# Tensor-engine idle time filled: the first key/value unit of context block 1 issued around the global-maximum chain, and warm-up matmuls placed before the expert loop

A Trainium2 kernel in raw Bass, reviewed for correctness before it was run.

## The reference

~~~python
import numpy as np
import jax
import jax.numpy as jnp
def _softmax(x, axis=-1):
    return jax.nn.softmax(x, axis=axis)
def _gelu(x):
    return jax.nn.gelu(x, approximate=True)
def _silu(x):
    return jax.nn.silu(x)
def _sigmoid(x):
    return jax.nn.sigmoid(x)
def _layernorm(x, axis=-1, eps=1e-05):
    m = jnp.mean(x, axis=axis, keepdims=True)
    v = jnp.var(x, axis=axis, keepdims=True)
    return (x - m) / jnp.sqrt(v + eps)
def _scatter_add(tgt, idx, src, axis=0):
    return tgt.at[idx].add(src)
def _segment_sum(src, seg, n):
    return jax.ops.segment_sum(src, seg, n)
kernel_name = 'mk_perceiver_d1_seqx_r2_4c6a2c'
def setup_inputs(seed: int=0):
    np.random.seed(seed)
    _w = jnp.asarray
    def _rec_inputs():
        import jax
        import jax.numpy as jnp
        _rk = jax.random.key(seed)
        x = -0.0003929 + 0.9999 * jax.random.normal(jax.random.fold_in(_rk, 1), (2, 512, 512), jnp.float32)
        _lenS = 512 - jax.random.randint(jax.random.fold_in(_rk, 7), (2,), 0, max(1, 512 // 4) + 1, jnp.int32)
        _lenS2 = 8192 - jax.random.randint(jax.random.fold_in(_rk, 8), (2,), 0, max(1, 8192 // 4) + 1, jnp.int32)
        _ctx_768P = jax.random.normal(jax.random.fold_in(_rk, 11), (2, 16, 384), jnp.float32)
        _ctx_768c = jax.random.dirichlet(jax.random.fold_in(_rk, 511), 0.3 * jnp.ones((16,), jnp.float32), (2, 8192))
        _ctx_768t = jnp.einsum('bsk,bkd->bsd', _ctx_768c, _ctx_768P)
        _ctx_768t = _ctx_768t * jax.lax.rsqrt(jnp.mean(jnp.square(_ctx_768t)) + 1e-12) * 0.953939
        ctx_768 = 0.00095986 + 0.999812 * (_ctx_768t + 0.3 * jax.random.normal(jax.random.fold_in(_rk, 611), (2, 8192, 384), jnp.float32))
        _validS = jnp.arange(512)[None, :] < _lenS[:, None]
        _validS2 = jnp.arange(8192)[None, :] < _lenS2[:, None]
        _causal = jnp.tril(jnp.ones((512, 512), dtype=bool))
        mask_BxS2_bf1 = jnp.ones((2, 8192), dtype=bool)
        return (x, ctx_768, mask_BxS2_bf1)
    x, ctx_768, mask_BxS2_bf1 = _rec_inputs()
    def _L0_xattn_setup():
        import jax, jax.numpy as jnp
        import numpy as np
        DIM = 512
        CTX_DIM = 384
        HEADS = 16
        key = jax.random.key(seed)
        ks = jax.random.split(key, 7)
        B, N, M = (4, 2048, 128)
        x = jax.random.normal(ks[0], (B, N, DIM), dtype=jnp.float32)
        context = jax.random.normal(ks[1], (B, M, CTX_DIM), dtype=jnp.float32)
        context_mask = jnp.ones((B, M), dtype=bool)
        s_d = 1.0 / np.sqrt(DIM)
        s_c = 1.0 / np.sqrt(CTX_DIM)
        Wq = jax.random.normal(ks[2], (DIM, DIM), dtype=jnp.float32) * s_d
        Wk = jax.random.normal(ks[3], (CTX_DIM, DIM), dtype=jnp.float32) * s_c
        Wv = jax.random.normal(ks[4], (CTX_DIM, DIM), dtype=jnp.float32) * s_c
        Wo = jax.random.normal(ks[5], (DIM, DIM), dtype=jnp.float32) * s_d
        return {'x': x, 'context': context, 'context_mask': context_mask, 'Wq': Wq, 'Wk': Wk, 'Wv': Wv, 'Wo': Wo}
    _L0_xattn_all = _L0_xattn_setup()
    _L0_xattn_in = {k: v for k, v in _L0_xattn_all.items() if k in ('Wq', 'Wk', 'Wv', 'Wo')}
    del _L0_xattn_all
    def _L0_attn_setup():
        import jax, jax.numpy as jnp
        import numpy as np
        import math
        D_MODEL = 512
        N_HEAD = 16
        HEAD_DIM = D_MODEL // N_HEAD
        def _split_heads(t):
            B, S, _ = t.shape
            return t.reshape(B, S, N_HEAD, HEAD_DIM).transpose(0, 2, 1, 3)
        key = jax.random.key(seed)
        ks = jax.random.split(key, 9)
        B, S = (2, 1024)
        x = jax.random.normal(ks[0], (B, S, D_MODEL), dtype=jnp.float32)
        w = lambda k, std: jax.random.normal(k, (D_MODEL, D_MODEL), dtype=jnp.float32) * std
        return {'x': x, 'Wq_amp': w(ks[1], 0.02), 'Wk_amp': w(ks[2], 0.02), 'Wq_phi': w(ks[3], 0.005), 'Wk_phi': w(ks[4], 0.005), 'Wv': w(ks[5], 0.02), 'Wo': w(ks[6], 0.02), 'score_log_scale': jnp.zeros((N_HEAD,), dtype=jnp.float32)}
    _L0_attn_all = _L0_attn_setup()
    _L0_attn_in = {k: v for k, v in _L0_attn_all.items() if k in ('Wq_amp', 'Wk_amp', 'Wq_phi', 'Wk_phi', 'Wv', 'Wo', 'score_log_scale')}
    del _L0_attn_all
    def _L0_ffn_setup():
        import jax, jax.numpy as jnp
        import numpy as np
        E = 16
        K = 2
        LOAD = 1.0
        def _dispatch(xb, pb, cap):
            T, C = xb.shape
            top_k_probs, ei = jax.lax.top_k(pb, K)
            flat = ei.swapaxes(0, 1).ravel()
            one_hot = jax.nn.one_hot(flat, E, dtype=jnp.int32)
            pos = jnp.cumsum(one_hot, axis=0) * one_hot
            pos = pos.reshape(K, T, E).swapaxes(0, 1)
            pos = jnp.max(pos, axis=-1) - 1
            ei2 = flat.reshape(K, T).swapaxes(0, 1)
            xr = jnp.repeat(xb, K, axis=0)
            buf = jnp.zeros((E, cap, C), xb.dtype)
            buf = buf.at[ei2.ravel(), pos.ravel()].set(xr, mode='drop')
            return (top_k_probs, pos, ei2, buf)
        def _collect(eo_b, ei_b, pos_b, tk_b):
            out = eo_b[ei_b, pos_b]
            return jnp.sum(tk_b[..., None] * out, axis=1)
        key = jax.random.key(seed)
        k1, k2, k3, k4, k5 = jax.random.split(key, 5)
        B, T, C, H = (8, 2048, 512, 256)
        n_layer = 12
        x = jax.random.normal(k1, (B, T, C), dtype=jnp.float32)
        w_router = jax.random.normal(k2, (C, E), dtype=jnp.float32) * 0.02
        w_fc = jax.random.normal(k3, (E, C, H), dtype=jnp.float32) * 0.02
        w_gate = jax.random.normal(k4, (E, C, H), dtype=jnp.float32) * 0.02
        w_proj = jax.random.normal(k5, (E, H, C), dtype=jnp.float32) * (0.02 * (2 * n_layer) ** (-0.5))
        return {'x': x, 'w_router': w_router, 'w_fc': w_fc, 'w_gate': w_gate, 'w_proj': w_proj}
    _L0_ffn_all = _L0_ffn_setup()
    _L0_ffn_in = {k: v for k, v in _L0_ffn_all.items() if k in ('w_router', 'w_fc', 'w_gate', 'w_proj')}
    del _L0_ffn_all
    return {'x': x, 'ctx_768': ctx_768, 'mask_BxS2_bf1': mask_BxS2_bf1, 'L0_xattn_Wq': _L0_xattn_in['Wq'], 'L0_xattn_Wk': _L0_xattn_in['Wk'], 'L0_xattn_Wv': _L0_xattn_in['Wv'], 'L0_xattn_Wo': _L0_xattn_in['Wo'], 'L0_attn_Wq_amp': _L0_attn_in['Wq_amp'], 'L0_attn_Wk_amp': _L0_attn_in['Wk_amp'], 'L0_attn_Wq_phi': _L0_attn_in['Wq_phi'], 'L0_attn_Wk_phi': _L0_attn_in['Wk_phi'], 'L0_attn_Wv': _L0_attn_in['Wv'], 'L0_attn_Wo': _L0_attn_in['Wo'], 'L0_attn_score_log_scale': _L0_attn_in['score_log_scale'], 'L0_ffn_w_router': _L0_ffn_in['w_router'], 'L0_ffn_w_fc': _L0_ffn_in['w_fc'], 'L0_ffn_w_gate': _L0_ffn_in['w_gate'], 'L0_ffn_w_proj': _L0_ffn_in['w_proj']}
def reference(x, ctx_768, mask_BxS2_bf1, L0_xattn_Wq, L0_xattn_Wk, L0_xattn_Wv, L0_xattn_Wo, L0_attn_Wq_amp, L0_attn_Wk_amp, L0_attn_Wq_phi, L0_attn_Wk_phi, L0_attn_Wv, L0_attn_Wo, L0_attn_score_log_scale, L0_ffn_w_router, L0_ffn_w_fc, L0_ffn_w_gate, L0_ffn_w_proj):
    import jax
    import jax.numpy as jnp
    def _L0_xattn_ref(x, context, context_mask, Wq, Wk, Wv, Wo):
        import jax, jax.numpy as jnp
        import numpy as np
        DIM = 512
        CTX_DIM = 384
        HEADS = 16
        B, N, _ = x.shape
        M = context.shape[1]
        hd = DIM // HEADS
        scale = hd ** (-0.5)
        q = (x @ Wq).reshape(B, N, HEADS, hd).transpose(0, 2, 1, 3)
        k = (context @ Wk).reshape(B, M, HEADS, hd).transpose(0, 2, 1, 3)
        v = (context @ Wv).reshape(B, M, HEADS, hd).transpose(0, 2, 1, 3)
        scores = jnp.einsum('bhid,bhjd->bhij', q, k) * scale
        max_neg = -jnp.finfo(scores.dtype).max
        scores = jnp.where(context_mask[:, None, None, :], scores, max_neg)
        attn = jax.nn.softmax(scores, axis=-1)
        out = jnp.einsum('bhij,bhjd->bhid', attn, v)
        out = out.transpose(0, 2, 1, 3).reshape(B, N, DIM)
        return out @ Wo
    def _L0_attn_ref(x, Wq_amp, Wk_amp, Wq_phi, Wk_phi, Wv, Wo, score_log_scale):
        import jax, jax.numpy as jnp
        import numpy as np
        import math
        D_MODEL = 512
        N_HEAD = 16
        HEAD_DIM = D_MODEL // N_HEAD
        def _split_heads(t):
            B, S, _ = t.shape
            return t.reshape(B, S, N_HEAD, HEAD_DIM).transpose(0, 2, 1, 3)
        B, S, _ = x.shape
        eps = 1e-06
        q_amp = _split_heads(jax.nn.softplus(x @ Wq_amp.T))
        k_amp = _split_heads(jax.nn.softplus(x @ Wk_amp.T))
        q_phi = _split_heads(math.pi * jnp.tanh(x @ Wq_phi.T))
        k_phi = _split_heads(math.pi * jnp.tanh(x @ Wk_phi.T))
        q_amp = q_amp / jnp.sqrt(jnp.mean(q_amp * q_amp, axis=-1, keepdims=True) + eps)
        k_amp = k_amp / jnp.sqrt(jnp.mean(k_amp * k_amp, axis=-1, keepdims=True) + eps)
        q_cos = q_amp * jnp.cos(q_phi)
        q_sin = q_amp * jnp.sin(q_phi)
        k_cos = k_amp * jnp.cos(k_phi)
        k_sin = k_amp * jnp.sin(k_phi)
        scores = (jnp.einsum('bhqd,bhkd->bhqk', q_cos, k_cos) + jnp.einsum('bhqd,bhkd->bhqk', q_sin, k_sin)) / math.sqrt(HEAD_DIM)
        scores = scores * jnp.exp(score_log_scale)[None, :, None, None]
        mask = jnp.tril(jnp.ones((S, S), dtype=bool))
        scores = jnp.where(mask[None, None], scores, -jnp.inf)
        attn = jax.nn.softmax(scores, axis=-1)
        v = _split_heads(x @ Wv.T)
        out = jnp.einsum('bhqk,bhkd->bhqd', attn, v)
        out = out.transpose(0, 2, 1, 3).reshape(B, S, D_MODEL)
        return out @ Wo.T
    def _L0_ffn_ref(x, w_router, w_fc, w_gate, w_proj):
        import jax, jax.numpy as jnp
        import numpy as np
        E = 16
        K = 2
        LOAD = 1.0
        def _dispatch(xb, pb, cap):
            T, C = xb.shape
            top_k_probs, ei = jax.lax.top_k(pb, K)
            flat = ei.swapaxes(0, 1).ravel()
            one_hot = jax.nn.one_hot(flat, E, dtype=jnp.int32)
            pos = jnp.cumsum(one_hot, axis=0) * one_hot
            pos = pos.reshape(K, T, E).swapaxes(0, 1)
            pos = jnp.max(pos, axis=-1) - 1
            ei2 = flat.reshape(K, T).swapaxes(0, 1)
            xr = jnp.repeat(xb, K, axis=0)
            buf = jnp.zeros((E, cap, C), xb.dtype)
            buf = buf.at[ei2.ravel(), pos.ravel()].set(xr, mode='drop')
            return (top_k_probs, pos, ei2, buf)
        def _collect(eo_b, ei_b, pos_b, tk_b):
            out = eo_b[ei_b, pos_b]
            return jnp.sum(tk_b[..., None] * out, axis=1)
        B, T, C = x.shape
        cap = int(LOAD * K * max(1, T / E))
        g = jnp.einsum('btc,ce->bte', x, w_router)
        gate_probs = jax.nn.softmax(g, axis=-1)
        top_k_probs, positions, indices, expert_inputs = jax.vmap(lambda xb, pb: _dispatch(xb, pb, cap))(x, gate_probs)
        expert_inputs = jnp.swapaxes(expert_inputs, 0, 1).reshape(E, B * cap, C)
        gg = jnp.einsum('enc,ech->enh', expert_inputs, w_gate)
        h = jnp.einsum('enc,ech->enh', expert_inputs, w_fc)
        h = jax.nn.silu(gg) * h
        o = jnp.einsum('enh,ehc->enc', h, w_proj)
        expert_outputs = jnp.swapaxes(o.reshape(E, B, cap, C), 0, 1)
        y = jax.vmap(_collect)(expert_outputs, indices, positions, top_k_probs)
        return y
    x = x + _L0_xattn_ref(_layernorm(x, axis=-1), ctx_768, mask_BxS2_bf1, L0_xattn_Wq, L0_xattn_Wk, L0_xattn_Wv, L0_xattn_Wo)
    x = x + _L0_attn_ref(_layernorm(x, axis=-1), L0_attn_Wq_amp, L0_attn_Wk_amp, L0_attn_Wq_phi, L0_attn_Wk_phi, L0_attn_Wv, L0_attn_Wo, L0_attn_score_log_scale)
    x = x + _L0_ffn_ref(_layernorm(x, axis=-1), L0_ffn_w_router, L0_ffn_w_fc, L0_ffn_w_gate, L0_ffn_w_proj)
    return x
_drawn_inputs = setup_inputs
def setup_inputs(seed=0):
    import zlib
    import numpy as np
    out = dict(_drawn_inputs(seed))
    spreads = {'L0_attn_score_log_scale': (0.0, 0.8)}
    factors = {'L0_attn_Wq_amp': 8.0,
     'L0_attn_Wk_amp': 8.0,
     'L0_attn_Wq_phi': 8.0,
     'L0_attn_Wk_phi': 8.0,
     'L0_ffn_w_router': 8.0,
     'L0_ffn_w_fc': 8.0,
     'L0_ffn_w_gate': 8.0,
     'L0_ffn_w_proj': 8.0}
    for name, (base, spread) in spreads.items():
        noise = np.random.default_rng([zlib.crc32(name.encode()), seed]).standard_normal(out[name].shape)
        drawn = base * np.exp(spread * noise) if base else spread * noise
        out[name] = jnp.asarray(drawn.astype(out[name].dtype))
    for name, factor in factors.items():
        out[name] = (out[name] * factor).astype(out[name].dtype)
    return out
~~~

## The kernel before

This version passed the check below.

Parts that the change does not touch are left out, as marked.

~~~python
from contextlib import ExitStack
import concourse.bass as bass
from concourse import mybir
ALU = mybir.AluOpType
ACT = mybir.ActivationFunctionType
F32 = mybir.dt.float32
F16 = mybir.dt.float16
BF16 = mybir.dt.bfloat16
U32 = mybir.dt.uint32
U8 = mybir.dt.uint8
I32 = mybir.dt.int32
AX = mybir.AxisListType
PI = 3.141592653589793
WS = 64.0
CS = 16.0
KS = 16.0
ROOT = 32.0 ** 0.5
BOUND = 64.0
XS = 16.0
UNIT = 1.0 / (XS * WS)
HALVES = 2
SCORE = 1.0 / (KS * KS * ROOT)
BIG = 3.4028234663852886e38
FLAT = "p k n -> p (k n)"
STEPS = 512
PRODUCTS = [(c, wi, ci) for c in range(3) for wi, ci in ((0, 0), (0, 1), (1, 0))]
CHUNKS = [(c, xi, wi) for c in range(4) for xi, wi in ((0, 0), (0, 1), (1, 0))]
NW = 7
PARTS = ((0, 1), (1, 4), (4, 9), (9, 16))
# ... lines 30 to 43 left out
GENERAL = ("pe", "dve", "act", "d0", "d1", "d2", "d3", "d4")
def general_stages():
# ... lines 46 to 53 left out
    return stages, base
def general_path(A, S, sem, sb, ps, ident, xs, att, mv, rs, fx, wsm, xn2, xT2, t1):
    f = {k: sem(f"f_{k}") for k in GENERAL}
    (s_q, s_w, s_kv, s_m0, s_a0, s_m1, s_a1, s_o, s_b), total = general_stages()
# ... lines 58 to 93 left out
    def pe(e):
        begin(e, s_q, 0)
        for t in range(8):
# ... lines 97 to 99 left out
            for k in range(4):
                p = e.transpose(ps[:, t % 2, k * 128:k * 128 + 128], xn[:, t, k * 128:k * 128 + 128], ident[:])
            p.then_inc(f["pe"], 1)
        e.wait_ge(f["act"], s_q.at("act", 0, 10))
# ... lines 104 to 122 left out
        for z in (s_a0, s_a1):
            with e.Fori(0, 16) as i:
# ... lines 125 to 127 left out
                for t in range(4):
                    if t:
                        e.wait_ge(f["dve"], z.at("dve", i, 36 * t))
                    for k in range(16):
                        if k > 3:
                            e.wait_ge(f["dve"], z.at("dve", i, 36 * t + 2 * k - 6))
                        e.matmul(ps[:, k % 4, :], qh[:, t * 128:t * 128 + 128], kh[:, k, :], start=True,
                                 stop=True).then_inc(f["pe"], 1)
                    for k in range(16):
                        e.wait_ge(f["act"], z.at("act", i, 17 * t + 1 + (k - 1 if k > 1 else 0)))
                        for j in range(4):
                            p = e.transpose(ps[:, 4 + k % 2, j * 128:j * 128 + 128],
                                            sc[:, 512 * k + 128 * j:512 * k + 128 * j + 128], ident[:])
                        p.then_inc(f["pe"], 1)
                        e.wait_ge(f["act"], z.at("act", i, 17 * t + 2 + k))
# ... lines 143 to 151 left out
        for t in range(8):
            if t:
                e.wait_ge(f["dve" if t < 5 else "act"], s_o.at("dve" if t < 5 else "act", 0, t))
            for k in range(4):
                p = e.transpose(ps[:, 0, k * 128:k * 128 + 128], at[:, t, k * 128:k * 128 + 128], ident[:])
            p.then_inc(f["pe"], 1)
            if t < 4:
# ... lines 159 to 165 left out
        for k in range(4):
            p = e.transpose(ps[:, 0, k * 128:k * 128 + 128], xn2[:, 0, k * 128:k * 128 + 128], ident[:])
        p.then_inc(f["pe"], 1)
        e.wait_ge(f["act"], s_b.at("act", 0, 1))
# ... lines 170 to 318 left out
def bank_users():
    number, empties = {}, []
    def user(what, name, value):
        number[what] = len(empties)
        empties.append((name, value))
    def unit(kb, u):
        user((kb, u), *(("klo", 4 * kb + u + 1) if u < 4 else ("vev", 4 * kb + u - 3)))
    for u in range(8):
        unit(0, u)
    for i in range(STEPS):
        if i % 2 == 0 and i // 16 < 31:
            unit(i // 16 + 1, i % 16 // 2)
        if i in SIDE and SIDE[i][1]:
            user(SIDE[i], "okr", 4 + SIDE[i][2] + 1)
# ... lines 333 to 337 left out
SIDE = {246 + 4 * g: ("finish", 0, g) for g in range(4)}
SIDE |= {266 + 4 * t: ("project", 0, t) for t in range(4)}
SIDE |= {502 + 4 * g: ("finish", 1, g) for g in range(3)}
BANK_OF, EMPTIED = bank_users()
BESIDE = {what: i // 4 for i, what in SIDE.items() if what[1] == 0}
def beside_bank(what):
    return 4 + (BESIDE[what] + 1) % 2
MOMENTS = (298, 330, 362, 394)
ROOTED = 426
ON_PE = [i for i in range(STEPS - 16, STEPS) if i % 4 > 1]
def added(i):
    return i + 1 - sum(x <= i for x in ON_PE)
def self_order(kept):
# ... lines 351 to 423 left out
    def follow(f, step):
# ... lines 425 to 428 left out
        elif step == "rT":
            bank = 2 if f < 6 else 3
            out.append(("rT", f, bank, fill((bank,))))
            empty((bank,), "rC", f + 1)
        elif step == "rC":
            out.append(("rC", f, 2 if f < 6 else 3))
        elif step == "router":
            bank = 1 if f < 5 else 3
            out.append(("router", f, bank, fill((bank,))))
            empty((bank,), "lg", f + 2)
        elif step == "logit":
            out.append(("logit", f, 1 if f < 5 else 3))
# ... lines 441 to 573 left out
CHOSEN = (slice(0, 4), slice(4, 7), slice(7, 8))
def score_bank(p):
    return 0 if p >= 56 and p % 2 else 4
def turn_bank(j):
    return 2 if j >= 112 and j % 2 else 6
def before_in(bank, j):
    return next((x for x in range(j - 1, -1, -1) if bank(x) == bank(j)), None)
SEMS = """const
 wk wv x0 x1 wq late zero wo2
 c0 c1 qw0 qw1 qw2 qw3 qx0 qx1 qx2 qx3 kw0 kw1 kw2 kw3 kr0 kr1 kr2 kr3 ku0 ku1 ku2 ku3 ws
 pool dve act hi0 chi lo0 wsplit split var root norm n1 xt xTc qry qlo unit khi klo vev maxs max1 bias esl
 sc ex add av oac fin dnc dnx okr att prj x2 flagm flag
 xn turn xTh xTs whi wlo relu p01 abs amp p23 p4 sv ms mroot msr phi tabs sin cos polar qkT QT KT
 score nmx prob scale pT tcD tcA cut value aT wom x3 lvar lroot lstat xn3 rT rC rM lg
 e0 e1 e2 e3 e4 e5 e6
 lgs pexp ohb cum cumr dst ciu sct0 eT xeT up sgx hT dn oe os0 os1 y out
""".split()
def build(nc, A, out):
    ctx = ExitStack()
    with ctx:
        def sem(name):
            return ctx.enter_context(nc.semaphore(name))
        def sb(name, shape, dt, stack=ctx):
            return stack.enter_context(nc.sbuf_tensor(name, shape, dt))
        S = {n: sem(f"s_{n}") for n in SEMS}
        kscr = nc.dram_tensor("kscr", [2, 4, 128, 2, 512], F16).ap()
        qscr = nc.dram_tensor("qscr", [8, 128, 2, 512], F16).ap()
        xbuf = nc.dram_tensor("xbuf", [4096, 512], F32).ap()
        obuf = nc.dram_tensor("obuf", [2048, 512], F32).ap()
        fx = {"q": nc.dram_tensor("fq", [2, 512, 512], F32).ap(),
              "k": nc.dram_tensor("fk", [32, 512, 512], F32).ap(),
              "v": nc.dram_tensor("fv", [32, 4, 128, 512], F32).ap(),
              "o": nc.dram_tensor("fo", [2, 512, 512], F32).ap()}
        ps = ctx.enter_context(nc.psum_tensor("ps", [128, 8, 512], F32))
        ident = sb("ident", [128, 128], F32)
        ones = sb("ones", [128, 128], F32)
        identb = sb("identb", [128, 128], BF16)
# ... lines 611 to 678 left out
        KT = sb("KT", [128, 8, 640], F32, s3)
        wo2 = sb("wo2", [128, 4, 512], F32, s3)
        pr = sb("pr", [128, 4, 512], F32, s3)
        QT = sb("QT", [128, 3, 8, 128], F32, s3)
# ... lines 683 to 699 left out
        xhl = xT2[:].rearrange("p a n -> p (a n)").bitcast(F16).rearrange("p (a b n) -> p a b n", a=2, b=2)
        general = general_path(A, S, sem, sb, ps, ident, xs, att, mv, rs, fx, wsm, xn2, xT2, t1)
        s6 = ExitStack()
        wx = sb("wx", [128, 4, 3072], F32, s6)
# ... lines 704 to 710 left out
        begun, order = self_order(False)
        kept = self_order(True)[1]
        first = {what: [ev for ev in begun if ev[0] == what] for what in ("turn", "p01", "p23")}
        def weights(x):
# ... lines 715 to 733 left out
        def sp(e):
# ... lines 735 to 806 left out
            for i in range(STEPS):
# ... lines 808 to 813 left out
                if i == 496:
                    e.wait_ge(S["unit"], 256)
                    e.wait_ge(S["split"], 31)
                    for x in range(4):
# ... lines 818 to 825 left out
            choose(e, "sp")
            e.dma_start(wo2[:], A["wo2"].rearrange("(k p) n -> p k n", p=128)).then_inc(S["wo2"], 16)
            def expert_load(x):
                for w, n in zip(weights(x), ("gate", "fc", "proj")):
# ... lines 830 to 838 left out
            for x in range(5, NW):
                expert_load(x)
            e.wait_ge(S["sct0"], 256)
            for q, (lo, hi) in enumerate(PARTS):
                e.dma_start(xe[:, lo:hi, :],
# ... lines 844 to 854 left out
        def pool(e):
            d = Count()
            e.memset(ident[:], 0.0).then_inc(S["pool"], 1)
            e.wait_ge(S["pool"], d.up())
            e.memset(maskm[:], 0.0).then_inc(S["pool"], 1)
# ... lines 860 to 863 left out
            e.memset(onesb[:], 1.0)
            e.affine_select(out=ident[:], in_=ident[:], compare_op=ALU.not_equal, fill=1.0, base=0,
                            pattern=[[-1, 128]], channel_multiplier=1).then_inc(S["pool"], 1)
            e.wait_ge(S["pool"], d.up())
            e.tensor_copy(identb[:], ident[:])
            e.iota(iot[:, 0, :], pattern=[[1, 16]], base=0, channel_multiplier=0, allow_small_or_imprecise_dtypes=True)
            e.iota(iot[:, 1, :], pattern=[[1, 16]], base=-100, channel_multiplier=0,
                   allow_small_or_imprecise_dtypes=True)
            e.iota(tro[:].rearrange("p k t -> p (k t)"), pattern=[[128, 16]], base=2048, channel_multiplier=1, allow_small_or_imprecise_dtypes=True)
            e.affine_select(out=maskm[:], in_=maskm[:], compare_op=ALU.is_ge, fill=1e30, base=0,
                            pattern=[[-1, 128]], channel_multiplier=1)
# ... lines 875 to 886 left out
            def scatter(rows, t):
                e.indirect_dma_start(out=xbuf, out_offset=bass.IndirectOffsetOnAxis(ap=rows, axis=0),
                                     in_=xn3[:, t, :], in_offset=None).then_inc(S["sct0"], 16)
            e.wait_ge(S["dst"], 1)
            for k in range(2):
# ... lines 892 to 901 left out
                e.wait_ge(S[f"os{x}"], 128)
            for j in (0, 8, 1, 9, 2, 10, 3, 11, 4, 12, 5, 13, 6, 14, 7, 15):
                e.indirect_dma_start(out=og[:, j, :], out_offset=None, in_=obuf,
                                     in_offset=bass.IndirectOffsetOnAxis(ap=ciu[:, j // 8, j % 8:j % 8 + 1],
                                                                      axis=0)
                                     ).then_inc(G[j % 8], 16)
        G = [sem(f"s_g{t}") for t in range(8)]
        def pe(e):
            def bank(what):
                k = BANK_OF[what]
                if k > 1:
                    e.wait_ge(S[EMPTIED[k - 2][0]], EMPTIED[k - 2][1])
                return 6 + k % 2
            def beside(what):
                e.wait_ge(S["oac"], BESIDE[what])
                return beside_bank(what)
            def unit(kb, u, lo, hi, at):
                j = kb % 2
                if lo == 0:
                    e.wait_ge(S["lo0"] if kb == 0 else S["split"], 1 if kb == 0 else kb)
                    e.wait_ge(S["wsplit"], u // 4 + 1)
                for n in range(lo, hi):
                    c, wi, ci_ = PRODUCTS[n]
                    if u < 4:
                        p = e.matmul(ps[:, at, :], wk[:, wi, c, u * 128:u * 128 + 128], chl[:, j, ci_, c, :],
                                     start=n == 0, stop=n == 8)
                    else:
                        p = e.matmul(ps[:, at, :], chl[:, j, ci_, c, u * 128 - 512:u * 128 - 384], wv[:, wi, c, :],
                                     start=n == 0, stop=n == 8)
                if hi == 9:
                    p.then_inc(S["unit"], 1)
            def whole(u):
                unit(0, u, 0, 9, bank((0, u)))
            def turned(tiles):
                for t in tiles:
                    e.wait_ge(S["n1"], t + 1)
                    if t > 3:
                        e.wait_ge(S["xTc"], t - 3)
                    for k in range(4):
                        p = e.transpose(ps[:, t % 4, k * 128:k * 128 + 128], xn[:, t, k * 128:k * 128 + 128], ident[:])
                    p.then_inc(S["xt"], 1)
            def queries(b, g):
                i = 4 * b + g
                e.wait_ge(S["xTc"], 4 * b + 4)
                if i > 1:
                    e.wait_ge(S["qlo"], i - 1)
                for k in range(4):
                    p = e.matmul(ps[:, 4 + i % 2, :], wq[:, k, g * 128:g * 128 + 128], xT[:, k, 512 * b:512 * b + 512],
                                 start=k == 0, stop=k == 3)
                p.then_inc(S["qry"], 1)
            whole(0)
            whole(1)
            e.wait_ge(S["const"], 1)
            turned(range(4))
            e.wait_ge(S["wq"], 16)
            queries(0, 0)
            whole(2)
            queries(0, 1)
            whole(3)
            queries(0, 2)
            queries(0, 3)
            for u in range(4, 8):
                whole(u)
            turned(range(4, 8))
            e.wait_ge(S["xTc"], 8)
            for g in range(4):
                e.wait_ge(S[f"kr{g}"], 16)
                e.wait_ge(S[f"ku{g}"], 16)
                e.wait_ge(S[f"qx{g}"], 64)
                if g:
                    e.wait_ge(S["maxs"], g)
                for h in range(4):
                    p = e.matmul(ps[:, h, :], kst[:, 0, 4 * g + h, 0:128], qst[:, 4 * g + h, :], start=True, stop=True)
                p.then_inc(S["max1"], 1)
                queries(1, g)
            e.wait_ge(S["maxs"], 5)
            e.matmul(ps[0:1, 0, 0:128], mx[:, 4:5], ident[:], start=True, stop=True).then_inc(S["max1"], 1)
            e.wait_ge(S["maxs"], 6)
            e.matmul(ps[:, 0, 0:1], ones[0:1, :], mx[0:1, 5:6], start=True, stop=True).then_inc(S["max1"], 1)
            def finish(b, g):
                at = 6 + BANK_OF["finish", b, g] % 2 if b else beside(("finish", b, g))
                e.wait_ge(S["add"], added(256 * b + 240 + 4 * g + 3))
                for h in range(4):
                    p = e.matmul(ps[32 * h:32 * h + 32, at, :], ones[:, 0:32], dacc[:, 4 * g + h, :], start=b == 0,
                                 stop=True)
                p.then_inc(S["fin"], 1)
            def project(b, t, lo, hi, at):
                if lo == 0:
                    e.wait_ge(S["att"], 4 * b + 4)
                    e.wait_ge(S["late"], 48)
                for g in range(lo, hi):
                    p = e.matmul(ps[:, at, :], att[:, g, t * 128:t * 128 + 128], wo[:, g, :], start=g == 0,
                                 stop=g == 3)
                if hi == 4:
                    p.then_inc(S["prj"], 1)
            def values(i):
                kb, g, ch, n = i // 16, i // 4 % 4, i % 4, i // 4
                if ch == 0 and n > 1:
                    e.wait_ge(S["oac"], n - 1)
                    what, b, x = SIDE.get(4 * n - 2, ("", 1, 0))
                    if b == 0:
                        e.wait_ge(S["okr" if what == "finish" else "x2"], x + 1)
                e.wait_ge(S["ex"], 2 * i + 2)
                e.wait_ge(S["vev"], 4 * kb + ch + 1)
                for h in range(4):
                    c = (4 * g + h) * 32
                    p = e.matmul(ps[32 * h:32 * h + 32, 4 + n % 2, :], vt[:, kb % 2, ch, c:c + 32],
                                 pt[:, (2 * i + h // 2) % 6, h % 2, :], start=ch == 0, stop=ch == 3)
                if i in ON_PE:
                    at = bank(("finish", 1, g)) if ch == 2 else 6 + BANK_OF["finish", 1, g] % 2
                    for h in range(4):
                        p = e.matmul(ps[32 * h:32 * h + 32, at, :], ones[:, 0:32], pt[:, (2 * i + h // 2) % 6, h % 2, :],
                                     start=ch == 2, stop=False)
                p.then_inc(S["av"], 1)
            def self_piece(ev):
                what, t = ev[0], ev[1]
                if what in ("turn", "p01", "p23", "p4", "qkT", "wo", "woT", "rT", "router", "colsum", "score", "scoreT", "cum", "cumE", "pT"):
                    for name, value in ev[-1]:
                        e.wait_ge(S[name], value)
                if what == "turn":
                    if t == 0:
                        e.wait_ge(S["ex"], 2 * STEPS - 1)
                    e.wait_ge(S["xn"], t + 1)
                    for k in range(4):
                        p = e.transpose(ps[:, 0, k * 128:k * 128 + 128], xn2[:, t % 2, k * 128:k * 128 + 128], ident[:])
                    p.then_inc(S["turn"], 1)
                elif what in ("p01", "p23", "p4"):
                    part = ev[2]
                    w0, b0, parts = {"p01": (0, 0, 4), "p23": (2, 2, 4), "p4": (4, 1, 2)}[what]
                    n = part // 2
                    e.wait_ge(S["xTs"], t + 1)
                    if t == 0:
                        e.wait_ge(S["ws"], 80)
                        e.wait_ge(S["ex"], 2 * STEPS)
                    if t == HALVES and part % 2 == 0:
                        e.wait_ge(S["wlo"], 2 * (w0 + n) + 2)
                    if t < HALVES:
                        for k in range(2 * (part % 2), 2 * (part % 2) + 2):
                            p = e.matmul(ps[:, b0 + n, :], xT2[:, t % 2, k * 128:k * 128 + 128], wsm[:, w0 + n, k, :],
                                         start=k == 0, stop=k == 3)
                    else:
                        for m in range(6 * (part % 2), 6 * (part % 2) + 6):
                            c, xi, wi = CHUNKS[m]
                            p = e.matmul(ps[:, b0 + n, :], xhl[:, t % 2, xi, c * 128:c * 128 + 128], whl[w0 + n][:, wi, c, :],
                                         start=m == 0, stop=m == 11)
                    if part == parts - 1:
                        p.then_inc(S[what], 1)
                elif what == "qkT":
                    w, half = ev[2], ev[3]
                    e.wait_ge(S["polar"], 2 * t + w + 1)
                    for k in range(4):
                        c = (8 * w + 4 * half + k) * 128
                        p = e.transpose(ps[:, 2 + half, k * 128:k * 128 + 128], qc[:, c:c + 128], ident[:])
                    p.then_inc(S["qkT"], 1)
                elif what == "project":
                    project(t, ev[2], 0, 4, bank(("project", t, ev[2])))
                elif what == "score":
                    p, t, hp = t, t // 8, t % 8
# ... lines 1060 to 1065 left out
                    for h, k in ((h, k) for h in range(2) for k in range(qb + 1)):
                        c = 128 * ((4 * b + k) % 5)
                        e.matmul(ps[:, bk + h, 128 * k:128 * k + 128], QT[64 * h:64 * h + 64, t % 3, hp, :],
                                 KT[64 * h:64 * h + 64, hp, c:c + 128], start=True, stop=k < qb)
                    for h in range(2):
                        m = e.matmul(ps[:, bk + h, nk - 128:nk], identb[:], maskm[:], start=False, stop=True)
                    m.then_inc(S["score"], 1)
                elif what == "scoreT":
# ... lines 1074 to 1080 left out
                    for k in range(qb + 1):
                        for h in range(2):
                            c = 128 * ((4 * b + k) % 5)
                            m = e.matmul(ps[:, bk + h, 128 * k:128 * k + 128], KT[64 * h:64 * h + 64, hp, c:c + 128],
                                         QT[64 * h:64 * h + 64, t % 3, hp, :], start=True, stop=True)
                    m.then_inc(S["score"], 1)
                elif what == "valueT":
# ... lines 1088 to 1101 left out
                    for h4 in range(4):
                        p = e.matmul(ps[32 * h4:32 * h4 + 32, 6, g * 128:g * 128 + 128], ones[:, 0:32],
                                     keysum[:, u, h4, :] if qb else pT[:, u, h4, 0:128], start=True, stop=not alone)
                    for k in alone:
                        for h4 in range(4):
# ... lines 1107 to 1109 left out
                elif what == "woT":
                    e.wait_ge(S["aT"], 4 * t + ev[3])
                    e.wait_ge(S["wo2"], 16)
                    for k in range(ev[2], ev[3]):
                        p = e.matmul(ps[:, 3 if t < 7 else 4, :], aTs[t % 2][:, k * 128:k * 128 + 128], wo2[:, k, :],
                                     start=k == 0, stop=k == 3)
                    if ev[3] == 4:
                        p.then_inc(S["wom"], 1)
                elif what == "pT":
# ... lines 1119 to 1125 left out
                    for k in range(qb + 1):
                        p = e.transpose(ps[:, bank_, k * 128:k * 128 + 128], pr[:, j % 4, k * 128:k * 128 + 128], ident[:])
                    p.then_inc(S["pT"], 1)
                elif what == "value":
                    n, t, g, u = t, t // 4, t % 4, t % 2
                    qb, b = t % 4, t // 4
                    e.wait_ge(S["tcD"], 2 * n + 2)
                    e.wait_ge(S["tcA"], 2 * n + 2)
                    e.wait_ge(S["sv"], t + 1)
                    if t == 7:
                        e.wait_ge(S["aT"], 7 + g)
                    elif g == 0 and t:
                        e.wait_ge(S["aT"], t)
                    if n == 0:
                        e.wait_ge(S["x2"], 8)
                    for k in range(qb + 1):
                        for h4 in range(4):
                            c = (4 * g + h4) * 32
                            p = e.matmul(ps[32 * h4:32 * h4 + 32, 7, g * 128:g * 128 + 128], sv[:, (4 * b + k) % 5, c:c + 32],
                                         pT[:, u, h4, k * 128:k * 128 + 128], start=k == 0, stop=k == qb)
                    p.then_inc(S["value"], 1)
                elif what == "wo":
                    e.wait_ge(S["aT"], t + 1 if t < 7 else 8 + ev[2])
                    e.wait_ge(S["wo2"], 16)
                    for k in range(ev[2], ev[3]):
                        p = e.matmul(ps[:, 3 if t < 7 else 4, :], aT[:, k * 128:k * 128 + 128], wo2[:, k, :], start=k == 0,
                                     stop=k == 3)
                    if ev[3] == 4:
                        p.then_inc(S["wom"], 1)
                elif what == "rT":
                    e.wait_ge(S["x3"], t + 1)
                    for k in range(4):
                        p = e.transpose(ps[:, ev[2], k * 128:k * 128 + 128], xs[:, t, k * 128:k * 128 + 128], ident[:])
                    p.then_inc(S["rT"], 1)
                elif what == "colsum":
                    e.wait_ge(S["late"], 48)
                    for k in range(4):
                        p = e.matmul(ps[:, 1, 0:16], ones[:], wr[:, k, :], start=k == 0, stop=k == 3)
                    p.then_inc(S["rM"], 1)
                elif what == "router":
                    e.wait_ge(S["rC"], t + 1)
                    e.wait_ge(S["late"], 48)
                    for k in range(4):
                        p = e.matmul(ps[:, ev[2], 0:16], aR[:, k * 128:k * 128 + 128], wr[:, k, :], start=k == 0,
                                     stop=k == 3)
                    p.then_inc(S["rM"], 1)
                elif what == "cum":
                    b, bank_ = t, ev[2]
                    e.wait_ge(S["ohb"], 2 * b + 1)
                    for x in range(8):
                        for q in range(x + 1):
                            p = e.matmul(ps[:, bank_, 128 + 16 * x:144 + 16 * x], (trib if q == x else onesb)[:],
                                         ohb[:, q // 4, 4 * b + q % 4], start=q == 0, stop=q == x)
                    p.then_inc(S["cum"], 1)
                elif what == "cumE":
                    e.wait_ge(S["ohb"], 2)
                    for x in range(3):
                        for q in range(x + 1):
                            p = e.matmul(ps[:, 2, 128 + 16 * x:144 + 16 * x], (trib if q == x else onesb)[:],
                                         ohb[:, 0, 4 + q], start=q == 0, stop=q == x)
                    p.then_inc(S["cum"], 1)
            e.wait_ge(S["bias"], 1)
            for i in range(STEPS):
                b, kb, g, ch = i // 256, i // 16, i // 4 % 4, i % 4
                if ch == 0:
                    e.wait_ge(S[f"kr{g}"], 16 * (kb + 1))
                    e.wait_ge(S[f"ku{g}"], 16 * (kb + 1))
                    if kb % 16 == 0:
                        e.wait_ge(S[f"qx{g}"], 64 * (b + 1))
                for half in range(2):
                    if i:
                        e.wait_ge(S["ex"], 2 * i - 1 + half)
                    for h2 in range(2):
                        h = 4 * g + 2 * half + h2
                        p = e.matmul(ps[:, 2 * half + h2, :], kst[:, kb % 2, h, ch * 128:ch * 128 + 128],
                                     qst[:, h, :], start=True, stop=True)
                    p.then_inc(S["sc"], 1)
                    n = 2 * (i % 2) + half
                    what, b_, x = SIDE.get(i - i % 2, ("", 0, 0))
                    if n == 1 and what == "finish":
                        finish(b_, x)
                    if n < 3 and kb < 31:
                        u = i % 16 // 2
                        if n == 0:
                            at = bank((kb + 1, u))
                        unit(kb + 1, u, 3 * n, 3 * n + 3, at)
                    if what == "project":
                        if n == 0:
                            side = beside((what, b_, x))
                        project(b_, x, n, n + 1, side)
                if i % 2 and i < STEPS - 1:
                    if i > 1:
                        values(i - 2)
                    values(i - 1)
            values(STEPS - 3)
            self_piece(first["turn"][0])
            values(STEPS - 2)
            values(STEPS - 1)
            for ev in first["p01"][:2]:
                self_piece(ev)
            finish(1, 3)
            for ev in first["p01"][2:] + first["p23"][:1]:
                self_piece(ev)
            at = bank("flag")
            e.wait_ge(S["flagm"], 1)
            e.matmul(ps[0:1, at, 0:128], flg[:, 0:1], ident[:], start=True, stop=True).then_inc(S["flagm"], 1)
            for ev in first["p23"][1:]:
                self_piece(ev)
            def self_attention(pieces):
                for ev in pieces:
                    self_piece(ev)
            choose(e, "pe", self_attention)
            def e_turn(x):
                s = x % 2
                e.wait_ge(S[f"qx{next(q for q, (lo, hi) in enumerate(PARTS) if x < hi)}"], 128 + 16)
                if x > 1:
                    e.wait_ge(S["xeT"], x - 1)
                for k in range(4):
                    p = e.transpose(ps[:, s, k * 128:k * 128 + 128], xe[:, x, k * 128:k * 128 + 128], ident[:])
                p.then_inc(S["eT"], 1)
            def e_up(x):
                s, (wg, wf, wp) = x % 2, weights(x)
                e.wait_ge(S["xeT"], x + 1)
                e.wait_ge(S[f"e{x % NW}"], 48 * (x // NW + 1))
                if x > 1:
                    e.wait_ge(S["hT"], x - 1)
                for i in range(4):
                    src = (wg, wf)[i // 2]
                    for k in range(4):
                        p = e.matmul(ps[:, 2 + s, i * 128:i * 128 + 128], src[:, k, (i % 2) * 128:(i % 2) * 128 + 128],
                                     xeT[:, s, k * 128:k * 128 + 128], start=k == 0, stop=k == 3)
                p.then_inc(S["up"], 1)
            def e_down(x):
                s, (wg, wf, wp) = x % 2, weights(x)
                e.wait_ge(S["hT"], x + 1)
                if x > 1:
                    e.wait_ge(S["oe"], x - 1)
                for i in range(2):
                    p = e.matmul(ps[:, 6 + s, :], hT[:, s, i, :], wp[:, i, :], start=i == 0, stop=i == 1)
                p.then_inc(S["dn"], 1)
            e_turn(0)
            for x in range(16):
                if x < 15:
                    e_turn(x + 1)
                e_up(x)
                if x:
                    e_down(x - 1)
            e_down(15)
        def act(e):
            own = Count()
            def table(k):
                e.add_instruction(mybir.InstLoadActFuncSet(name=f"I-{nc.next_id()}", act_func_set_id=k, ins=[],
                                                           outs=[]))
            def root(dst, src, var, n, done):
                e.wait_ge(S[var], n)
                e.activation(dst, src, ACT.Ln).then_inc(S["act"], 1)
                e.wait_ge(S["act"], own.up())
                e.activation(dst, dst, ACT.Exp, scale=-0.5).then_inc(S[done], 1)
            def turned(tiles):
                for t in tiles:
                    e.wait_ge(S["xt"], t + 1)
                    e.activation(xT[:, :, t * 128:t * 128 + 128], ps[:, t % 4, :].rearrange("p (k n) -> p k n", k=4),
                                 ACT.Copy).then_inc(S["xTc"], 1)
            def evict(kb, u):
                j, at = kb % 2, 6 + BANK_OF[kb, u] % 2
                e.wait_ge(S["unit"], 8 * kb + u + 1)
                if u < 4:
                    if u > 1:
                        e.wait_ge(S[f"kw{u - 2}"], 16 * (kb + 1))
                    elif kb:
                        e.wait_ge(S[f"kw{u + 2}"], 16 * kb)
                    e.activation(khl[:, u % 2, 0], ps[:, at, :], ACT.Copy, scale=KS / (WS * CS)).then_inc(S["khi"], 1)
                else:
                    if kb > 1:
                        e.wait_ge(S["av"], 16 * (kb - 1))
                    e.activation(vt[:, j, u - 4, :], ps[:, at, :], ACT.Copy,
                                 scale=1.0 / (WS * CS)).then_inc(S["vev"], 1)
            table(6)
            e.wait_ge(S["c0"], 16)
            e.activation(chl[:, 0, 0].rearrange(FLAT), craw[:, 0].rearrange(FLAT), ACT.Copy,
                         scale=CS).then_inc(S["hi0"], 1)
            root(rs[:, 0:4], ve[:, 0:4], "var", 1, "root")
            evict(0, 0)
            evict(0, 1)
            turned(range(4))
            evict(0, 2)
            evict(0, 3)
            evict(0, 4)
            evict(0, 5)
            root(rs[:, 4:8], ve[:, 4:8], "var", 2, "root")
            evict(0, 6)
            evict(0, 7)
            turned(range(4, 8))
            def finish(f):
                e.wait_ge(S["dnc"], f + 1)
                e.activation(dn_[:, 1], dn_[:, 0], ACT.Ln).then_inc(S["act"], 1)
                e.wait_ge(S["act"], own.up())
                e.activation(dn_[:, 1], dn_[:, 1], ACT.Exp, scale=-1.0).then_inc(S["dnx"], 1)
            absolute = 0
            def self_piece(ev):
                what, t = ev[0], ev[1]
                nonlocal absolute
                i = t % 2
                if what == "copy":
                    e.wait_ge(S["turn"], t + 1)
                    if t > 1:
                        e.wait_ge(S["p4"], t - 1)
                    if t < HALVES:
                        e.activation(xT2[:, i, :], ps[:, 0, :], ACT.Copy).then_inc(S["xTs"], 1)
                    else:
                        e.activation(xhl[:, i, 0], ps[:, 0, :], ACT.Copy, scale=XS).then_inc(S["xTh"], 1)
                elif what == "high":
                    e.wait_ge(S["ws"], 80)
                    if t > 1:
                        e.wait_ge(S["wlo"], 2 * t - 2)
                        e.wait_ge(S["p01" if t < 4 else "p23"], 2)
# ... lines 1342 to 1434 left out
            for i in range(STEPS):
# ... lines 1436 to 1450 left out
                if i % 16 in (6, 8, 10) and kb < 30:
                    j, c = kb % 2, i % 16 // 2 - 3
                    e.wait_ge(S[f"c{j}"], 16 * (kb // 2 + 2))
                    e.wait_ge(S["unit"], 8 * kb + 8)
                    e.activation(chl[:, j, 0, c], craw[:, j, c], ACT.Copy, scale=CS).then_inc(S["chi"], 1)
                if i % 2 and kb < 31:
# ... lines 1457 to 1957 left out
def kernel(**inputs):
# ... lines 1959 to 1965 left out
    arrays = {
# ... lines 1967 to 1969 left out
        "wqa": c(a["L0_attn_Wq_amp"].T), "wka": c(a["L0_attn_Wk_amp"].T), "wqp": c(a["L0_attn_Wq_phi"].T),
        "wkp": c(a["L0_attn_Wk_phi"].T), "wv2": c(a["L0_attn_Wv"].T), "wo2": c(a["L0_attn_Wo"].T),
        "sls": c(a["L0_attn_score_log_scale"]), "router": c(a["L0_ffn_w_router"]), "fc": c(a["L0_ffn_w_fc"]),
        "gate": c(a["L0_ffn_w_gate"]), "proj": c(a["L0_ffn_w_proj"]),
    }
    nc = bacc.Bacc("TRN2", target_bir_lowering=False, num_devices=1)
    aps = {n: nc.dram_tensor(f"in_{n}", v.shape, mybir.dt.from_np(v.dtype), kind="ExternalInput").ap()
           for n, v in arrays.items()}
    y = nc.dram_tensor("out_y", (1024, 512), F32, kind="ExternalOutput").ap()
# ... lines 1979 to 1982 left out
~~~

## The change

The change keeps the tensor engine occupied in two places where it used to wait. Unit (1, 0) of the key/value projections is issued around the small matmuls that turn the score maximum into a bias, so steps 0 and 1 of the main loop no longer carry it. Before the expert phase, once 13 of the 16 row scatters have landed, four throwaway fp32 matmuls of `ident` against `wo2` run so that the array clock is up when the expert matmuls start. No result depends on the throwaway product.

~~~diff
--- before.py
+++ after.py
@@ -973,12 +973,15 @@
                 for h in range(4):
                     p = e.matmul(ps[:, h, :], kst[:, 0, 4 * g + h, 0:128], qst[:, 4 * g + h, :], start=True, stop=True)
                 p.then_inc(S["max1"], 1)
                 queries(1, g)
+            at = bank((1, 0))
+            unit(1, 0, 0, 6, at)
             e.wait_ge(S["maxs"], 5)
             e.matmul(ps[0:1, 0, 0:128], mx[:, 4:5], ident[:], start=True, stop=True).then_inc(S["max1"], 1)
             e.wait_ge(S["maxs"], 6)
             e.matmul(ps[:, 0, 0:1], ones[0:1, :], mx[0:1, 5:6], start=True, stop=True).then_inc(S["max1"], 1)
+            unit(1, 0, 6, 9, at)
             def finish(b, g):
                 at = 6 + BANK_OF["finish", b, g] % 2 if b else beside(("finish", b, g))
                 e.wait_ge(S["add"], added(256 * b + 240 + 4 * g + 3))
                 for h in range(4):
@@ -1203,9 +1206,9 @@
                     n = 2 * (i % 2) + half
                     what, b_, x = SIDE.get(i - i % 2, ("", 0, 0))
                     if n == 1 and what == "finish":
                         finish(b_, x)
-                    if n < 3 and kb < 31:
+                    if n < 3 and kb < 31 and i > 1:
                         u = i % 16 // 2
                         if n == 0:
                             at = bank((kb + 1, u))
                         unit(kb + 1, u, 3 * n, 3 * n + 3, at)
@@ -1262,8 +1265,13 @@
                     e.wait_ge(S["oe"], x - 1)
                 for i in range(2):
                     p = e.matmul(ps[:, 6 + s, :], hT[:, s, i, :], wp[:, i, :], start=i == 0, stop=i == 1)
                 p.then_inc(S["dn"], 1)
+            def keep_busy():
+                e.wait_ge(S["sct0"], 16 * 13)
+                for n in range(4):
+                    e.matmul(ps[:, 3, :], ident[:], wo2[:, n, :], start=True, stop=True)
+            keep_busy()
             e_turn(0)
             for x in range(16):
                 if x < 15:
                     e_turn(x + 1)
~~~

## The check

The check is the build for the chip, then a run in the instruction-level simulator with its race detector on. The run must end, and the outputs must be finite and agree with the reference within bounds. The ways it can end:

A. it passes
B. a data race: two accesses to the same memory (SBUF, PSUM or DRAM) that nothing orders, a PSUM bank conflict among them
C. a semaphore race: a wait that different increments can meet, or an increment or clear that is not ordered with a wait and can change what the wait sees
D. deadlock or hang: instructions wait on each other for ever, whether the build finds the cycle, the simulator stops, or the run times out
E. NaN or inf turns up in an output or on the way
F. wrong values: finite, but they differ from the reference by more than the check allows
G. a read of memory that was never written or still holds another tile's data, or an access out of bounds
H. the build refuses the kernel: no space, an operand or instruction that the hardware rules do not allow, or a check of the builder such as low-precision accumulation
I. the chip stops the program with an error

## The review, before the run

**Unit (1, 0), work and counts.** `unit(1, 0, 0, 6, at)` and `unit(1, 0, 6, 9, at)` cover products 0 to 8 once, with `start=n == 0` and `stop=n == 8` intact. The loop used to issue them at i=0 (n=0, 1) and i=1 (n=2). `i > 1` removes exactly those three thirds. `S["unit"]` still reaches 9 once, in PE order, and `evict(1, 0)` waits for 9. Safe.

**Its bank.** `BANK_OF[(1, 0)]` is 8, so `bank` waits for user 6, which is unit (0, 6): `vev` >= 3. It returns bank 6. The max-chain matmuls between the two parts write bank 0, `queries` uses banks 4 and 5, and scores use 0 to 3. No other start flag falls in bank 6 while the group is open. Safe.

**Its inputs.** `unit` still waits for `split` >= 1 and `wsplit` >= 1 before reading `chl[:, 1]`. The new risk is a cycle. PE now blocks on `split` before it issues the fifth and sixth `max1` increments. If the engine making split 1 first waits for `max1` 5 or for `bias`, nothing moves. Its producer is not shown. Block 1 is prepared outside the visible loop code, which handles block kb+2, so an early split is plausible but not proven.

**keep_busy, PSUM.** It writes bank 3. Earlier bank-3 readers include the router copies (f >= 6) and the logits (f >= 5). The last `cum` waits for `ohb` >= 3, which needs those reads, and it precedes keep_busy in PE order. `cumE` covers only k=0 of tiles 4 to 6, so probably 8 + 3 = 11 scatters can go before that `cum` is read. Waiting for 13 then implies its result was consumed. The next bank-3 user is `e_up(1)`, also on PE. Safe on that reading.

**keep_busy, semaphore.** `e.wait_ge(S["sct0"], 16 * 13)` is a partial count over 16 DMAs that may be in flight together. The Trainium skill's DMA page says an intermediate total does not identify which transfers landed. No scatter data is read here, but a strict semaphore check could object. Elsewhere the visible code waits for the full `sct0` count of 256.

**keep_busy, the operand.** This is the least trusted place. `wo2` belongs to stack `s3`, and `wx` is allocated later from a separate stack, `s6`. Bytes per partition:
- `KT`: 8·640·4 = 20480
- `wo2`: 4·512·4 = 8192
- `pr`: 8192
- `QT`: 3·8·128·4 = 12288

The sum is 49152. `wx` is 4·3072·4 = 49152, the same figure. That strongly suggests `wx` overlays these four buffers. On that layout `wo2` occupies bytes 20480 to 28672, and the 12288-byte slots 1 and 2 of `wx` both cut into it.

SP issues `for x in range(5, NW): expert_load(x)` before its own `sct0` wait. Before the change, `wo` and `woT` were the last readers of `wo2`, so the reuse could be ordered by `wom`.

keep_busy adds a PE read of `wo2[:, n, :]` after that point. PE waits only for `sct0`. The expert semaphores `e{x % NW}` are awaited later, in `e_up`, and nothing visible makes SP wait for keep_busy. The expert-weight DMA write and the PE read would then be unordered. If `xe` covers those bytes instead, the same holds: SP starts that load at `sct0` 256 without hearing from PE.

The outputs would still be right, since bank 3 is overwritten with `start`. Only the race detector would object.

**Shapes and numerics.** `ident[:]` 128x128 by 128x512 fp32 into one bank is legal. The product is never read, so no value changes.

The hidden allocation lines could still place `wo2` clear of every expert buffer.

A 0.21, B 0.50, C 0.13, D 0.10, E 0.01, F 0.02, G 0.02, H 0.01, I 0.00

Forecast: B

## The result

The version failed with a semaphore race.

~~~text
SemaphoreRace: PE (I-26152) waits for semaphore $228 s_sct0 >= 208, which can be met by Pool (I-1415) (incremented it to 16), Pool (I-1418) (incremented it to 32), Pool (I-1421) (incremented it to 48), Pool (I-1424) (incremented it to 64), Pool (I-1427) (incremented it to 80), Pool (I-1430) (incremented it to 96), Pool (I-1433) (incremented it to 112), Pool (I-1436) (incremented it to 128), Pool (I-1440) (incremented it to 144), Pool (I-1443) (incremented it to 160), Pool (I-1446) (incremented it to 176), Pool (I-1450) (incremented it to 192), Pool (I-1453) (incremented it to 208) and also by Pool (I-1424) (incremented it to 64), Pool (I-1427) (incremented it to 80), Pool (I-1430) (incremented it to 96), Pool (I-1433) (incremented it to 112), Pool (I-1436) (incremented it to 128), Pool (I-1440) (incremented it to 144), Pool (I-1443) (incremented it to 160), Pool (I-1446) (incremented it to 176), Pool (I-1450) (incremented it to 192), Pool (I-1453) (incremented it to 208), Pool (I-1456) (incremented it to 224), Pool (I-1459) (incremented it to 240), Pool (I-1462) (incremented it to 256): on hardware the wait may pass after either.
~~~

## Why

The fault is one line of `keep_busy`: `e.wait_ge(S["sct0"], 16 * 13)`. The semaphore is raised by the row scatters on Pool, each ending in `.then_inc(S["sct0"], 16)`. The tool's message names sixteen distinct Pool instructions, from I-1415 to I-1462, which bring the count to 256. SP's own wait agrees: `e.wait_ge(S["sct0"], 256)` asks for all sixteen.

The new wait asks for 208, which is thirteen increments of 16. Any thirteen of the sixteen add up to 208. The message gives two such sets:
- I-1415 to I-1453, the first thirteen.
- I-1424 to I-1462, the last thirteen, which leaves out I-1415, I-1418 and I-1421.

The second set is possible only if nothing orders the later scatters behind the first three. A shared semaphore counts completions and does not say whose they are. The Trainium skill's page on DMA bandwidth and descriptors says the same: a DMA's increments come from up to 16 engines that finish independently, DMAs in flight are not ordered, and a count shared between them can be filled by a later one. So "208" has no single meaning, and the checker reports that the wait may pass after either set.

SP's wait escapes the objection because 256 is the whole total. It can be met only when every increment has arrived, in whatever order.

No repair is shown. The smallest one the evidence supports is to raise the wait in `keep_busy` to the full total, `e.wait_ge(S["sct0"], 16 * 16)` (not run). That removes the cause, since all sixteen scatters are then needed, rather than hiding it.

It should add no cycle. The next thing PE does is `e_turn(0)`, which waits for `S["qx0"]` at `128 + 16`. SP issues the `xe` loads in code order after its own wait for 256, and those loads appear to feed that semaphore; their increments are in lines left out. The cost is that the four matmuls start later. They could still overlap the `xe` load.

If an earlier start is wanted, the wait needs an event that only one set of increments can meet, such as a separate semaphore for the first scatters, waited for at its full total (not run).

The other two edits have no part in this message. Moving `unit(1, 0, ...)` ahead and adding `i > 1` to the loop touch `unit`, `split`, `wsplit` and `vev`, never `sct0`.

The evidence does not settle what else the check would find. The four matmuls read `wo2` and write bank 3 late in the kernel. Whether expert buffers reuse the bytes of `wo2`, and what orders that reuse, lies in lines left out. The message neither supports nor excludes a data race there.

## On a chip

No harm from this race is visible in the code shown: the wait stands directly before four matmuls that read `ident` and `wo2`, not scattered rows, their product is never used, and the reads of `xe` that follow have a wait of their own. The skill's DMA page gives each scatter at most 16 increments here, so a count of 208 needs at least thirteen issued scatters, though it does not tell which have landed. The same wait in front of a read of `xbuf` could let stale rows through; that is an inference from the same page, not run.

## The review in hindsight

The review found the cause and chose another letter. It wrote that 208 is "a partial count over 16 DMAs that may be in flight together" and that "a strict semaphore check could object", then gave C 0.13 and B 0.50.

The step that went wrong was the weighing. "No scatter data is read here" was allowed to soften the semaphore fault, but whether different increments can meet a wait does not depend on what is read after it. The arithmetic was visible: increments of 16, a total of 256 in SP's wait, and 13 of 16 in the new one.

Against that, the forecast rested mainly on `wx` overlaying `KT`, `wo2`, `pr` and `QT`, inferred from two equal sizes of 49152 bytes. The addresses and SP's waits before the late loads were in lines left out. That suspicion was worth naming, but it was weaker than a fault that the printed wait and increments point to directly.

## What to carry to other kernels

When a change adds a wait on a semaphore that several DMAs raise, compare the awaited value with the total the semaphore reaches once all the increments that can be in flight together have landed. A value below that total can be met by different subsets unless something orders the DMAs, and the check rejected such a wait here although the four matmuls behind it read none of the scattered rows. Wait for the full total, or give the early transfers their own semaphore and wait for its full total. Throwaway warm-up work needs the same scrutiny as real work, since its waits are checked too.
